# Two-layer network: phazor recurrence, attention and top-two expert mixtures

A Trainium2 kernel in raw Bass, and a series of changes to it. Each change is traced through the code, then its result is given.

The batch is cut into `G` groups of `SEQ = 2` sequences, and each group passes through three stages named `l`, `a` and `f`. Every engine runs its own program, and `plan` plays one common step order so that a pass of the loop works on stage `l` of group `i + 1`, stage `a` of group `i` and stage `f` of group `i - 1`. The sync engine loads `xin` and stores `x4`, the tensor engine fills the eight PSUM banks, the scalar engine evaluates activations, the vector engine does norms, routing and residuals, and GpSimd does powers, masks and weighting. Every group reuses the same buffers. Order between and within engines comes from semaphores that only count up, with `Signal.at(g, n)` giving the count after step `n` of group `g`.

## The inputs

The reference program's inputs, by name, type and shape:

~~~text
L0_attn_x: float32 [16, 256, 128]
L0_attn_phazor_init_re: float32 [128]
L0_attn_phazor_init_im: float32 [128]
L0_attn_phazor_angle: float32 [128]
L0_attn_ln_minus_ln_phazor_abs: float32 [128]
L0_attn_last_conv_re: float32 [128]
L0_attn_last_conv_im: float32 [128]
L0_attn_ln_phazor_scale: float32 [128]
L0_ffn_router: float32 [128, 8]
L0_ffn_experts_gate: float32 [8, 128, 64]
L0_ffn_experts_up: float32 [8, 128, 64]
L0_ffn_experts_down: float32 [8, 64, 128]
L0_ffn_shared_gate: float32 [128, 128]
L0_ffn_shared_up: float32 [128, 128]
L0_ffn_shared_down: float32 [128, 128]
L1_attn_gamma: float32 [128]
L1_attn_w_q: float32 [128, 1024]
L1_attn_w_kv: float32 [128, 2048]
L1_attn_null_kv: float32 [16, 4, 64]
L1_attn_q_scale: float32 [64]
L1_attn_k_scale: float32 [64]
L1_attn_w_out: float32 [1024, 128]
L1_ffn_router_w: float32 [128, 4]
L1_ffn_router_b: float32 [4]
L1_ffn_load_balancer: float32 [4]
L1_ffn_sw_w1: float32 [128, 512]
L1_ffn_sw_w3: float32 [128, 512]
L1_ffn_sw_w2: float32 [512, 128]
L1_ffn_me_eq_w: float32 [128, 128]
L1_ffn_me_eq_b: float32 [128]
L1_ffn_me_wv: float32 [128, 128]
L1_ffn_me_bv: float32 [128]
L1_ffn_me_wo: float32 [128, 128]
L1_ffn_me_bo: float32 [128]
L1_ffn_me_c1w: float32 [128, 256]
L1_ffn_me_c1b: float32 [256]
L1_ffn_me_c2w: float32 [256, 128]
L1_ffn_me_c2b: float32 [128]
L1_ffn_ce_syn_w: float32 [128, 128]
L1_ffn_ce_syn_b: float32 [128]
L1_ffn_ce_wv: float32 [128, 128]
L1_ffn_ce_bv: float32 [128]
L1_ffn_ce_wo: float32 [128, 128]
L1_ffn_ce_bo: float32 [128]
L1_ffn_ce_n1g: float32 [128]
L1_ffn_ce_n1b: float32 [128]
L1_ffn_ce_f1w: float32 [128, 256]
L1_ffn_ce_f1b: float32 [256]
L1_ffn_ce_f2w: float32 [256, 128]
L1_ffn_ce_f2b: float32 [128]
L1_ffn_ce_n2g: float32 [128]
L1_ffn_ce_n2b: float32 [128]
L1_ffn_ce_gen_w: float32 [128, 128]
L1_ffn_ce_gen_b: float32 [128]
L1_ffn_ml_w1: float32 [128, 512]
L1_ffn_ml_b1: float32 [512]
L1_ffn_ml_w2: float32 [512, 128]
L1_ffn_ml_b2: float32 [128]
~~~

## The kernel

This version passes the check below. Parts that the changes do not touch are left out, as marked.

~~~python
from contextlib import ExitStack
import numpy as np
from concourse import mybir
F32 = mybir.dt.float32
I32 = mybir.dt.int32
U32 = mybir.dt.uint32
ALU = mybir.AluOpType
ACT = mybir.ActivationFunctionType
AX_X = mybir.AxisListType.X
P = 128
EPS = 1e-5
TWO_PI = 6.283185307179586
ROUND = 12582912.0
class Signal:
    def __init__(self, sem, per):
        self.sem, self.per = sem, per
    def at(self, g, n=None):
        return g * self.per + (self.per if n is None else n)
class Norm:
    def __init__(self, sb, signal, name, more=0, twice=False):
        self.six = sb(name + "_six", [P, 4, 6])
        self.mv = sb(name + "_mv", [P, 4, 2])
# ... lines 23 to 27 left out
def program(nc, a, out, store_what="x4"):
    x = a["L0_attn_x"]
    B, L, D = x.shape
    SEQ = 2
    G = B // SEQ
    T = SEQ * L // P
    N = T * P
    H, DH, NULLS = 16, 64, 2
# ... lines 36 to 43 left out
    SLOPES = [start * start ** i for i in range(H)]
    MID = P // 2 - 1
    with ExitStack() as ctx:
        def sb(name, shape, dt=F32):
            return ctx.enter_context(nc.sbuf_tensor(name, shape, dt))
        def sem(name):
            return ctx.enter_context(nc.semaphore(name))
        def signal(name, per):
            return Signal(sem(name), per)
        bank = [ctx.enter_context(nc.psum_tensor(f"bank{i}", [P, 512], F32)) for i in range(8)]
        ident = sb("ident", [P, P])
# ... lines 55 to 178 left out
        me_raw = [mixed[:, 2, 128 * i:128 * i + 128] for i in range(3)]
        me_c1 = mixed[:, 2, 384:640]
        me_p1 = mixed[:, 2, 640:896]
        me_p2 = mixed[:, 3, 0:256]
        ce_raw = [mixed[:, 3, 256 + 128 * i:384 + 128 * i] for i in range(3)]
        ce_v2 = mixed[:, 3, 640:768]
        time = kT[:, 0, 0:L + 1]
        phase = kT[:, 1, 0:L + 1]
        turns = kT[:, 2, 0:L + 1]
        frac = kT[:, 3, 0:L + 1]
        rpow = kT[:, 4, 0:L + 1]
        part_a = kT[:, 5, 0:L + 1]
        part_b = kT[:, 6, 0:L + 1]
        wT = [kT[:, 7, 128 * i:128 * i + 128] for i in range(4)] + [qT[:, 7, 128 * i:128 * i + 128] for i in range(3)]
        wqT = qT[:, 0:2, :].rearrange("p a (c n) -> p (a c) n", n=P)
        colb = [qT[:, 2, 128 * i:128 * i + 128] for i in range(3)]
        row_tmp = [qT[:, 3, 128 * i:128 * i + 128] for i in range(4)]
        lb_row = qT[:, 4, 0:8]
        zraw = sb("zraw", [P, 2])
        loaded0 = sem("loaded0")
        loaded1 = sem("loaded1")
        loaded2 = sem("loaded2")
        made = sem("made")
        pool_made = sem("pool_made")
        act_made = sem("act_made")
        pe_made = sem("pe_made")
        all_set = sem("all_set")
        dve_passed = sem("dve_passed")
        pool_passed = sem("pool_passed")
        x_loaded = signal("x_loaded", 16)
        stored = signal("stored", 16)
        n_x = Norm(sb, signal, "n_x")
        n_y = Norm(sb, signal, "n_y", more=1)
        n_l = Norm(sb, signal, "n_l")
        n_d = Norm(sb, signal, "n_d", more=1)
        n_a = Norm(sb, signal, "n_a", twice=True)
        n_o = Norm(sb, signal, "n_o", more=1)
        n_m = Norm(sb, signal, "n_m")
        n_c = Norm(sb, signal, "n_c")
        n_c2 = Norm(sb, signal, "n_c2")
        n_f = Norm(sb, signal, "n_f", more=1)
        l_turned = signal("l_turned", 3)
        l_conv = signal("l_conv", 6)
        l_gain = signal("l_gain", 2)
        l_cols = signal("l_cols", 2)
        l_routed = signal("l_routed", 2)
        l_pick = signal("l_pick", 10 + 2 * T)
        l_coefd = signal("l_coefd", 1)
        l_exp = signal("l_exp", 1)
        l_gu = signal("l_gu", J0 + 1)
        l_tanh = signal("l_tanh", J0 + 1)
        l_hid = signal("l_hid", 3 * J0 + 2)
        l_down = signal("l_down", 1)
        a_kept = signal("a_kept", 1)
        a_turned = signal("a_turned", 1)
        a_cols = signal("a_cols", 1)
# ... lines 235 to 275 left out
        f_e = signal("f_e", T)
        f_eb = signal("f_eb", 2 * T)
        f_ew = signal("f_ew", T)
        def rows3(ap):
            return ap.rearrange("p (t d) -> p t d", t=T)
        LOADS2 = 50
        POOL_MADE = 8 + H + 5 + 4
        ACT_MADE = 17
        MADE_FRAC = 4 + 10
        MADE_NKSS = MADE_FRAC + 18 + T * NULLS + 1 + 9
        MADE_RAW = MADE_NKSS + 3 + 2 + 4 + 3
        MADE_PAD = MADE_RAW + 8
        MADE_V2 = MADE_PAD + 1
        block = ctx.enter_context(nc.Block())
        def order(l, m, f):
            S = []
# ... lines 292 to 316 left out
        def play(steps, S, l, m, f):
            group = {"l": l, "a": m, "f": f}
            for s in S:
                if s[0] in steps:
                    steps[s[0]](group[s[0][0]], *s[1:])
        def plan(eng, steps):
            play(steps, order(1, 0, 0), 0, None, None)
            play(steps, order(1, 1, 0), 1, 0, None)
            with eng.Fori(1, G - 1) as i:
                play(steps, order(1, 1, 1), i + 1, i, i - 1)
            play(steps, order(0, 1, 1), None, G - 1, G - 2)
            play(steps, order(0, 0, 1), None, None, G - 1)
        def known(g):
            return isinstance(g, int)
        def first(g):
            return known(g) and g == 0
        xv = x.rearrange("(g s) (b p) d -> g p (s b) d", s=SEQ, p=P)
        ov = out.rearrange("(g s) (b p) d -> g p (s b) d", s=SEQ, p=P)
        @block.sync
        def _(sp):
            def load_x(g):
                if not first(g):
                    sp.wait_ge(n_y.steps.sem, n_y.steps.at(g - 1))
                sp.dma_start(xin[:], xv[g]).then_inc(x_loaded.sem, 16)
            def store(g):
                sp.wait_ge(n_f.steps.sem, n_f.steps.at(g))
                sp.dma_start(ov[g], {"x1": x1, "x2": x2n, "x3": x3, "x4": x4}[store_what][:]).then_inc(stored.sem, 16)
            column = lambda v: v.rearrange("(p a) -> p a", a=1)
            columns = lambda v: v.rearrange("(c p) -> p c", p=P)
            row = lambda v, n=P: v.partition_broadcast(n)
            load_x(0)
            for name, v in (("lnabs", "L0_attn_ln_minus_ln_phazor_abs"), ("angle", "L0_attn_phazor_angle"),
                            ("scale", "L0_attn_ln_phazor_scale"), ("init_re", "L0_attn_phazor_init_re"),
                            ("init_im", "L0_attn_phazor_init_im"), ("last_re", "L0_attn_last_conv_re"),
                            ("last_im", "L0_attn_last_conv_im")):
                sp.dma_start(col[name], column(a[v])).then_inc(loaded0, 16)
            for dst, src in (
                (w0_router[:], a["L0_ffn_router"]),
                (w0_gate[:, 0:HID0].rearrange("p (e d) -> p e d", e=E0), a["L0_ffn_experts_gate"].rearrange("e h d -> h e d")),
                (w0_up[:, 0:HID0].rearrange("p (e d) -> p e d", e=E0), a["L0_ffn_experts_up"].rearrange("e h d -> h e d")),
                (w0_gate[:, HID0:], a["L0_ffn_shared_gate"]),
                (w0_up[:, HID0:], a["L0_ffn_shared_up"]),
                (w0_down[:, 0:J0, :], a["L0_ffn_experts_down"].rearrange("e d h -> (e d) h").rearrange("(j p) h -> p j h", p=P)),
                (w0_down[:, J0, :], a["L0_ffn_shared_down"]),
            ):
                sp.dma_start(dst, src).then_inc(loaded1, 16)
            nkv = a["L1_attn_null_kv"].rearrange("h (n two) d -> (h n) two d", two=2)
            loads = [
                (w_q[:], a["L1_attn_w_q"]), (w_kv[:], a["L1_attn_w_kv"]),
                (w_out[:], a["L1_attn_w_out"].rearrange("(c p) d -> p c d", p=P)),
                (col["gamma"], column(a["L1_attn_gamma"])),
                (vec[0:64, 14:15], column(a["L1_attn_q_scale"])), (vec[64:128, 14:15], column(a["L1_attn_q_scale"])),
                (vec[0:64, 15:16], column(a["L1_attn_k_scale"])), (vec[64:128, 15:16], column(a["L1_attn_k_scale"])),
                (qs_row, row(a["L1_attn_q_scale"], 32)), (ks_row, row(a["L1_attn_k_scale"], 32)),
                (nk_rows, nkv[:, 0, :]), (nv_rows, nkv[:, 1, :]),
                (w1_router[:, 0:E1], a["L1_ffn_router_w"]),
                (b1_router[:, 0:E1], row(a["L1_ffn_router_b"])), (lb_row[:, 0:E1], row(a["L1_ffn_load_balancer"])),
                (w_sw1[:], a["L1_ffn_sw_w1"]), (w_sw3[:], a["L1_ffn_sw_w3"]),
                (w_sw2[:], a["L1_ffn_sw_w2"].rearrange("(c p) d -> p c d", p=P)),
                (me_raw[0], a["L1_ffn_me_eq_w"]), (me_raw[1], a["L1_ffn_me_wv"]), (me_raw[2], a["L1_ffn_me_wo"]),
                (me_c1, a["L1_ffn_me_c1w"]), (w_c2[:], a["L1_ffn_me_c2w"].rearrange("(c p) d -> p c d", p=P)),
                (col["eq_b"], column(a["L1_ffn_me_eq_b"])), (col["me_bv"], column(a["L1_ffn_me_bv"])),
                (col["me_bo"], column(a["L1_ffn_me_bo"])), (c1b, columns(a["L1_ffn_me_c1b"])),
                (ce_raw[0], a["L1_ffn_ce_syn_w"]), (ce_raw[1], a["L1_ffn_ce_wv"]), (ce_raw[2], a["L1_ffn_ce_wo"]),
                (col["syn_b"], column(a["L1_ffn_ce_syn_b"])), (col["ce_bv"], column(a["L1_ffn_ce_bv"])),
                (row_tmp[0], row(a["L1_ffn_ce_bo"])), (row_tmp[1], row(a["L1_ffn_ce_f2b"])),
                (row_tmp[2], row(a["L1_ffn_ce_gen_b"])), (row_tmp[3], row(a["L1_ffn_ce_n1b"])),
                (row_g1[:], row(a["L1_ffn_ce_n1g"])),
                (col["n1g"], column(a["L1_ffn_ce_n1g"])), (col["n1b"], column(a["L1_ffn_ce_n1b"])),
                (col["n2g"], column(a["L1_ffn_ce_n2g"])), (col["n2b"], column(a["L1_ffn_ce_n2b"])),
                (w_f1[:], a["L1_ffn_ce_f1w"]), (w_f2[:], a["L1_ffn_ce_f2w"].rearrange("(c p) d -> p c d", p=P)),
                (f1b, columns(a["L1_ffn_ce_f1b"])), (w_gen[:], a["L1_ffn_ce_gen_w"]),
                (w_ml1[:], a["L1_ffn_ml_w1"]), (w_ml2[:], a["L1_ffn_ml_w2"].rearrange("(c p) d -> p c d", p=P)),
                (b_ml[:], columns(a["L1_ffn_ml_b1"])),
                (row_out[:, 1, :], row(a["L1_ffn_me_c2b"])), (row_out[:, 3, :], row(a["L1_ffn_ml_b2"])),
            ]
            for dst, src in loads:
                sp.dma_start(dst, src, allow_slow_non_contiguous=True).then_inc(loaded2, 16)
            assert len(loads) == LOADS2
            load_x(1)
            with sp.Fori(1, G - 1) as i:
                load_x(i + 1)
                store(i - 1)
            store(G - 2)
            store(G - 1)
            sp.wait_ge(stored.sem, stored.at(G - 1))
        @block.gpsimd
        def _(pool):
            n = [0]
            def made_by(i):
                n[0] += 1
                i.then_inc(pool_made, 1)
            made_by(pool.memset(ident[:], 0.0))
            made_by(pool.memset(causal[:], 1.0))
            made_by(pool.memset(sel[:], 1.0))
            made_by(pool.iota(time, pattern=[[1, L + 1]], base=0, channel_multiplier=0, allow_small_or_imprecise_dtypes=True))
            made_by(pool.iota(expert_no[:].rearrange("p t e -> p (t e)"), pattern=[[0, T], [1, 8]], base=0, channel_multiplier=0, allow_small_or_imprecise_dtypes=True))
            made_by(pool.iota(part_no[:], pattern=[[0, 1]], base=0, channel_multiplier=1, allow_small_or_imprecise_dtypes=True))
            made_by(pool.iota(par_i[:], pattern=[[0, 2]], base=0, channel_multiplier=1))
            made_by(pool.memset(minus_half[:], -0.5))
            for h in range(H):
                made_by(pool.memset(slope[:, h:h + 1], SLOPES[h]))
            made_by(pool.memset(val[:, :, :, DH], 1.0))
            made_by(pool.memset(nv_pad, 0.0))
            made_by(pool.memset(w1_router[:, E1:8], 0.0))
            made_by(pool.memset(b1_router[:, E1:8], -1e30))
            made_by(pool.memset(row_out[:, 0, :], 0.0))
            pool.wait_ge(pool_made, 3)
            made_by(pool.affine_select(out=ident[:], in_=ident[:], compare_op=ALU.not_equal, fill=1.0, base=0,
                                       pattern=[[-1, P]], channel_multiplier=1))
            made_by(pool.affine_select(out=causal[:], in_=causal[:], compare_op=ALU.is_ge, fill=0.0, base=0,
                                       pattern=[[1, P]], channel_multiplier=-1))
            made_by(pool.affine_select(out=sel[:], in_=sel[:], compare_op=ALU.is_ge, fill=0.0, base=0,
                                       pattern=[[1, HID0]], channel_multiplier=-(HID0 // E0)))
            pool.wait_ge(pool_made, n[0])
            made_by(pool.affine_select(out=sel[:], in_=sel[:], compare_op=ALU.is_ge, fill=0.0, base=HID0 // E0 - 1,
                                       pattern=[[-1, HID0]], channel_multiplier=HID0 // E0))
            assert n[0] == POOL_MADE
            pool.wait_ge(made, MADE_NKSS)
            pool.tensor_tensor(nk_ss[:, 1:2], nk_ss[:, 0:1], minus_half[0:32, 0:1], ALU.pow).then_inc(pool_made, 1)
            pool.wait_ge(pool_made, POOL_MADE + 1)
            def root(norm):
                def step(g):
                    pool.wait_ge(norm.steps.sem, norm.steps.at(g, 9))
                    pool.tensor_tensor(norm.rstd[:], norm.var[:], minus_half[:, 0:4], ALU.pow).then_inc(norm.rooted.sem, 1)
                return step
            def conv_gains(g):
                for k, w in enumerate((conv_a, conv_b)):
                    pool.wait_ge(l_conv.sem, l_conv.at(g, 3 + k))
                    pool.tensor_tensor(conv[:, k, :].rearrange("p (s t) -> p s t", s=SEQ),
                                       conv[:, 2 + k, :].rearrange("p (s t) -> p s t", s=SEQ),
                                       w[:].unsqueeze(1).to_broadcast([P, SEQ, L]), ALU.mult).then_inc(l_gain.sem, 1)
            def keep_x2(g):
                if not first(g):
                    pool.wait_ge(n_o.steps.sem, n_o.steps.at(g - 1))
                pool.wait_ge(n_d.steps.sem, n_d.steps.at(g))
                pool.sem_inc(pool_passed, 1)
                pool.tensor_copy(x2[:], x2n[:]).then_inc(a_kept.sem, 1)
                root(n_a)(g)
            def norms(g, t):
                for k in range(2):
                    pool.wait_ge(a_ss.sem, a_ss.at(g, 6 * t + 3 * (k + 1)))
                    pool.tensor_tensor(rnorm[:, k, t, :], sumsq[:, k, :], minus_half[:], ALU.pow).then_inc(a_root.sem, 1)
            def mask(g, h):
                pool.wait_ge(a_exp.sem, a_exp.at(g, 2 * h + 1))
                pd = rows3(p_diag[:, h % 2, :])
                pool.tensor_tensor(pd, pd, causal[:].unsqueeze(1).to_broadcast([P, T, P]), ALU.mult).then_inc(a_mask.sem, 1)
            def ce_residual(g):
                root(n_c)(g)
            def ce_residual2(g):
                pool.wait_ge(n_c.steps.sem, n_c.steps.at(g))
                pool.tensor_tensor(ce_res, ce_rows, row_g1[:].unsqueeze(1).to_broadcast([P, T, D]), ALU.mult).then_inc(f_res.sem, 1)
                pool.wait_ge(f_res.sem, f_res.at(g, 1))
                pool.tensor_tensor(ce_res, ce_res, row_res[:].unsqueeze(1).to_broadcast([P, T, D]), ALU.add).then_inc(f_res.sem, 1)
            def weigh(g, t):
                pool.wait_ge(f_eb.sem, f_eb.at(g, 2 * t + 1))
                pool.tensor_tensor(mix_e, mix_e, pick1[:, 0, t, 0:E1].unsqueeze(2).to_broadcast([P, E1, D]),
                                   ALU.mult).then_inc(f_ew.sem, 1)
            plan(pool, {
                "l_stats": root(n_x), "l_scan": conv_gains, "l_back": root(n_y), "l_res": root(n_l), "l_down": root(n_d),
                "a_stats": keep_x2, "a_proj": norms, "a_scores": mask, "a_out": root(n_o),
                "f_stats": root(n_m), "f_ce": ce_residual, "f_ce_apply": ce_residual2, "f_ce2": root(n_c2),
                "f_out": weigh, "f_end_stats": root(n_f),
            })
        @block.scalar
        def _(act):
            n = [0]
            def made_by(i):
                n[0] += 1
                i.then_inc(act_made, 1)
# ... lines 487 to 519 left out
            def to_cols(g):
                act.wait_ge(l_turned.sem, l_turned.at(g, 3))
                act.activation(xlT[:], bank[6][:], ACT.Copy).then_inc(l_cols.sem, 1)
            def exps0(g):
                act.wait_ge(l_pick.sem, l_pick.at(g, 2 + 2 * T))
                act.activation(exp0[:], exp0[:], ACT.Exp).then_inc(l_exp.sem, 1)
            def coef_cols(g):
                act.wait_ge(l_routed.sem, l_routed.at(g, 2))
                act.activation(coef0T[:], bank[7][0:E0, :], ACT.Copy).then_inc(l_cols.sem, 1)
            def tanh_l(g, j):
                act.wait_ge(l_gu.sem, l_gu.at(g, j + 1))
                act.activation(tanh0[:], bank[4][:], ACT.Tanh, scale=0.5).then_inc(l_tanh.sem, 1)
            def a_apply(g):
                act.wait_ge(a_turned.sem, a_turned.at(g))
                act.activation(xaT[:], bank[0][:], ACT.Copy).then_inc(a_cols.sem, 1)
            ITEM_BANK = (2, 3, 0, 1)
            def squares(g, t):
                for k in range(4):
# ... lines 538 to 540 left out
                    elif t:
                        act.wait_ge(a_ss.sem, a_ss.at(g, 6 * t - 2 + k))
                    elif not first(g):
                        act.wait_ge(a_ss.sem, a_ss.at(g - 1, 6 * T - 2 + k))
                    act.activation(square[:, k % 2, :], bank[ITEM_BANK[k]][:], ACT.Square).then_inc(a_sq.sem, 1)
# ... lines 546 to 559 left out
            def null_exps(g):
                act.wait_ge(a_nullc.sem, a_nullc.at(g, 3))
                act.activation(null_p[:], null_s[:], ACT.Exp).then_inc(a_nexp.sem, 1)
# ... lines 563 to 577 left out
            def f_apply(g):
                act.wait_ge(f_turned.sem, f_turned.at(g))
                act.activation(xmT[:], bank[4][:], ACT.Copy).then_inc(f_cols.sem, 1)
            def f_route(g):
                act.wait_ge(f_pick.sem, f_pick.at(g, 2 + 2 * T))
                act.activation(gap1[:], gap1[:], ACT.Tanh, scale=0.5).then_inc(f_gap.sem, 1)
            def f_sw(g, j):
                act.wait_ge(f_gu.sem, f_gu.at(g, j + 1))
                act.activation(tanh1, bank[4][:], ACT.Tanh, scale=0.5).then_inc(f_tanh.sem, 1)
            def f_me_(g, j):
                act.wait_ge(f_me.sem, f_me.at(g, j + 1))
                act.activation(hid_me[j], bank[7][:], ACT.Gelu, bias=b_me[:, j:j + 1]).then_inc(f_meg.sem, 1)
            def f_ml_(g, j):
                act.wait_ge(f_ml.sem, f_ml.at(g, j + 1))
                act.activation(hid_ml[j], bank[4 + j % 2][:], ACT.Gelu, bias=b_ml[:, j:j + 1]).then_inc(f_mlg.sem, 1)
            def f_ce_apply(g):
                act.wait_ge(f_ce.sem, f_ce.at(g, 2))
                act.activation(ce_T, bank[6][:], ACT.Copy).then_inc(f_cec.sem, 1)
            def f_relu_(g, j):
                act.wait_ge(f_r.sem, f_r.at(g, j + 1))
                act.activation(hid_relu[j], bank[6 + j][:], ACT.Relu, bias=b_f1[:, j:j + 1]).then_inc(f_relu.sem, 1)
            def f_ce2_apply(g):
                act.wait_ge(f_gT.sem, f_gT.at(g))
                act.activation(ce_T, bank[6][:], ACT.Copy).then_inc(f_cec.sem, 1)
# ... lines 602 to 609 left out
        def _(dve):
            n = [0]
            def link(i):
                n[0] += 1
                i.then_inc(made, 1)
                dve.wait_ge(made, n[0])
            V = nc.vector
# ... lines 617 to 679 left out
            assert n[0] == MADE_RAW, n[0]
            dve.wait_ge(act_made, 7)
            for c in range(8):
                link(V.tensor_copy(nv_pad[:, c, 4 * c:4 * c + 4], nv_zT[:, 4 * c:4 * c + 4]))
            assert n[0] == MADE_PAD
            dve.wait_ge(pe_made, 6)
            link(V.tensor_tensor(ce_v2, bank[5][:, 0:P], ident[:], ALU.add))
            assert n[0] == MADE_V2
            dve.wait_ge(pe_made, 10)
            link(V.tensor_copy(w_ce[:], bank[2][:, 0:P]))
            link(V.tensor_tensor(row_ce[:], bank[2][:, P:2 * P], row_tmp[0], ALU.add))
            link(V.tensor_tensor(row_out[:, 2, :], bank[2][:, 2 * P:3 * P], row_tmp[2], ALU.add))
            link(V.tensor_tensor(row_res[:], row_tmp[1], row_tmp[3], ALU.add))
            link(V.tensor_tensor(b_me[:], bank[3][:, 0:2], c1b, ALU.add))
            link(V.tensor_tensor(b_f1[:], bank[3][:, 2:4], f1b, ALU.add))
            link(V.tensor_copy(w_nk[:], bank[3][:, 8:8 + H * NULLS]))
            link(V.tensor_copy(w_nv[:], bank[4][0:H * NULLS, 256:256 + P]))
            link(V.tensor_scalar(w_f1[:], w_f1[:], col["n1g"], None, ALU.mult))
            link(V.tensor_scalar(w_gen[:], w_gen[:], col["n2g"], None, ALU.mult))
            dve.wait_ge(act_made, ACT_MADE)
            V.memset(zero_col[:], 0.0).then_inc(all_set, 1)
            dve.wait_ge(all_set, 1)
            def stats(norm, g, tile):
                s = norm.steps
                for t in range(T):
                    V.bn_stats(norm.six[:, t, :], tile(t)).then_inc(s.sem, 1)
                dve.wait_ge(s.sem, s.at(g, 4))
                dve.sem_inc(dve_passed, 1)
                for t in range(T):
                    V.bn_aggr(norm.mv[:, t, :], norm.six[:, t, :]).then_inc(s.sem, 1)
                dve.wait_ge(s.sem, s.at(g, 8))
                V.tensor_scalar(norm.var[:], norm.mv[:, :, 1], norm.scale, norm.add, ALU.mult, ALU.add).then_inc(s.sem, 1)
            def apply(norm, g, dst, tile):
                dve.wait_ge(norm.rooted.sem, norm.rooted.at(g))
                for t in range(T):
                    V.tensor_scalar(dst[:, t, :], tile(t), norm.mv[:, t, 0:1], norm.rstd[:, t:t + 1],
                                    ALU.subtract, ALU.mult).then_inc(norm.steps.sem, 1)
            def add_residual(norm, g, dst, normed, res):
                dve.wait_ge(norm.steps.sem, norm.steps.at(g, 13))
                V.tensor_tensor(dst[:], normed[:], res[:], ALU.add).then_inc(norm.steps.sem, 1)
            def l_stats(g):
                dve.wait_ge(x_loaded.sem, x_loaded.at(g))
                stats(n_x, g, lambda t: xin[:, t, :])
            def l_apply(g):
                apply(n_x, g, xn, lambda t: xin[:, t, :])
                dve.wait_ge(l_turned.sem, l_turned.at(g, 1))
                for k, w in enumerate((cos_t, sin_t)):
                    V.tensor_tensor(conv[:, k, :].rearrange("p (s t) -> p s t", s=SEQ),
                                    bank[6][:].rearrange("p (s t) -> p s t", s=SEQ),
                                    w[:, 0:L].unsqueeze(1).to_broadcast([P, SEQ, L]), ALU.mult).then_inc(l_conv.sem, 1)
                for k in range(2):
                    dve.wait_ge(l_conv.sem, l_conv.at(g, 1 + k))
                    V.tensor_tensor_scan(conv[:, 2 + k, :], decay_row[:], conv[:, k, :], 0.0, ALU.mult, ALU.add).then_inc(l_conv.sem, 1)
            def l_back(g):
                dve.wait_ge(l_gain.sem, l_gain.at(g))
                V.tensor_tensor(conv[:, 0, :], conv[:, 0, :], conv[:, 1, :], ALU.add).then_inc(l_conv.sem, 1)
                dve.wait_ge(l_conv.sem, l_conv.at(g, 5))
                V.tensor_tensor(conv[:, 0, :].rearrange("p (s t) -> p s t", s=SEQ),
                                conv[:, 0, :].rearrange("p (s t) -> p s t", s=SEQ),
                                conv_c[:].unsqueeze(1).to_broadcast([P, SEQ, L]), ALU.add).then_inc(l_conv.sem, 1)
                dve.wait_ge(l_turned.sem, l_turned.at(g, 2))
                stats(n_y, g, lambda t: bank[6][:, t * P:(t + 1) * P])
            def l_res(g):
                apply(n_y, g, xn, lambda t: bank[6][:, t * P:(t + 1) * P])
                add_residual(n_y, g, x1, xn, xin)
                dve.wait_ge(n_y.steps.sem, n_y.steps.at(g))
                stats(n_l, g, lambda t: x1[:, t, :])
            def l_norm(g):
                apply(n_l, g, xn, lambda t: x1[:, t, :])
            def l_route(g):
                s = l_pick
                dve.wait_ge(l_routed.sem, l_routed.at(g, 1))
                V.tensor_copy(logit0[:], bank[7][:, 0:T * 8].rearrange("p (t e) -> p t e", e=8)).then_inc(s.sem, 1)
                dve.wait_ge(s.sem, s.at(g, 1))
                dve.sem_inc(dve_passed, 1)
                for t in range(T):
                    V.max(top0[:, t, :], logit0[:, t, :]).then_inc(s.sem, 1)
                dve.wait_ge(s.sem, s.at(g, 1 + T))
                dve.sem_inc(dve_passed, 1)
                for t in range(T):
                    V.max_index(idx0[:, t, :], top0[:, t, :], logit0[:, t, :]).then_inc(s.sem, 1)
                V.tensor_tensor(exp0[:], top0[:], top0[:, :, 0:1].to_broadcast([P, T, 8]), ALU.subtract).then_inc(s.sem, 1)
            def l_coef(g):
                s = l_pick
                k = 2 + 2 * T
                dve.wait_ge(s.sem, s.at(g, k))
                V.tensor_copy(idf0[:], idx0[:, :, 0:2]).then_inc(s.sem, 1)
                dve.wait_ge(l_exp.sem, l_exp.at(g))
                V.tensor_reduce(sum0[:], exp0[:], AX_X, ALU.add).then_inc(s.sem, 1)
                dve.wait_ge(s.sem, s.at(g, k + 2))
                V.reciprocal(sum0[:], sum0[:]).then_inc(s.sem, 1)
                for j in range(2):
                    V.tensor_tensor(pick0[:, j, :, :], expert_no[:], idf0[:, :, j:j + 1].to_broadcast([P, T, 8]), ALU.is_equal).then_inc(s.sem, 1)
                dve.wait_ge(s.sem, s.at(g, k + 3))
                V.tensor_tensor(prob0[:], exp0[:, :, 0:2], sum0[:].unsqueeze(2).to_broadcast([P, T, 2]), ALU.mult).then_inc(s.sem, 1)
                dve.wait_ge(s.sem, s.at(g, k + 6))
                for j in range(2):
                    V.tensor_tensor(pick0[:, j, :, :], pick0[:, j, :, :], prob0[:, :, j:j + 1].to_broadcast([P, T, 8]), ALU.mult).then_inc(s.sem, 1)
                dve.wait_ge(s.sem, s.at(g, k + 8))
                V.tensor_tensor(pick0[:, 0, :, :], pick0[:, 0, :, :], pick0[:, 1, :, :], ALU.add).then_inc(l_coefd.sem, 1)
            def l_chunk(g, j):
                s = l_hid
                b = 3 * j
                dve.wait_ge(l_tanh.sem, l_tanh.at(g, j + 1))
                V.scalar_tensor_tensor(out=hid0[:, j, :], in0=tanh0[:], scalar=1.0, in1=bank[4][:], op0=ALU.add, op1=ALU.mult).then_inc(s.sem, 1)
                dve.wait_ge(s.sem, s.at(g, b + 1))
# ... lines 786 to 789 left out
            def l_down_(g):
                dve.wait_ge(l_down.sem, l_down.at(g))
                stats(n_d, g, lambda t: bank[7][:, t * P:(t + 1) * P])
            def l_end(g):
                apply(n_d, g, xn, lambda t: bank[7][:, t * P:(t + 1) * P])
                if not first(g):
                    dve.wait_ge(a_kept.sem, a_kept.at(g - 1))
                add_residual(n_d, g, x2n, xn, x1)
            def a_stats(g):
                dve.wait_ge(n_d.steps.sem, n_d.steps.at(g))
                stats(n_a, g, lambda t: x2n[:, t, :])
            def a_apply(g):
                apply(n_a, g, xa, lambda t: x2n[:, t, :])
            def a_null(g):
                dve.wait_ge(a_nulls.sem, a_nulls.at(g))
                V.tensor_copy(null_s[:], bank[3][:, 0:T * H * NULLS].rearrange("p (t h n) -> p t h n", h=H, n=NULLS)).then_inc(a_nullc.sem, 1)
            def a_sums(g, t):
                s = a_ss
                for k in range(2):
                    for j in range(2):
                        dve.wait_ge(a_sq.sem, a_sq.at(g, 4 * t + 2 * k + j + 1))
                        if j == 0 and (t or not first(g)):
                            dve.wait_ge(a_root.sem, a_root.at(g, 2 * t + k - 1))
                        V.tensor_reduce(sumsq[:, k, 8 * j:8 * j + 8], square[:, j, :].rearrange("p (h d) -> p h d", d=DH),
# ... lines 814 to 816 left out
            ITEM_BANK = (2, 3, 0, 1)
# ... lines 818 to 847 left out
            def a_out_(g):
                dve.wait_ge(a_out.sem, a_out.at(g))
                stats(n_o, g, lambda t: bank[3][:, t * P:(t + 1) * P])
            def a_end(g):
                apply(n_o, g, xa, lambda t: bank[3][:, t * P:(t + 1) * P])
                dve.wait_ge(a_kept.sem, a_kept.at(g))
                add_residual(n_o, g, x3, xa, x2)
            def f_stats(g):
                dve.wait_ge(n_o.steps.sem, n_o.steps.at(g))
                stats(n_m, g, lambda t: x3[:, t, :])
            def f_apply(g):
                apply(n_m, g, x4m, lambda t: x3[:, t, :])
            def f_ce_(g):
                dve.wait_ge(f_ce.sem, f_ce.at(g, 1))
                V.tensor_tensor(ce_rows, rows3(bank[6][:]), row_ce[:].unsqueeze(1).to_broadcast([P, T, D]), ALU.add).then_inc(f_ced.sem, 1)
                dve.wait_ge(f_ced.sem, f_ced.at(g, 1))
                stats(n_c, g, lambda t: ce_rows[:, t, :])
            def f_ce_apply(g):
                apply(n_c, g, ce_rows, lambda t: ce_rows[:, t, :])
            def f_ce2(g):
                dve.wait_ge(f_ce.sem, f_ce.at(g, 3))
                dve.wait_ge(f_res.sem, f_res.at(g))
                V.tensor_tensor(ce_rows, rows3(bank[6][:]), ce_res, ALU.add).then_inc(f_ced.sem, 1)
                dve.wait_ge(f_ced.sem, f_ced.at(g, 2))
                stats(n_c2, g, lambda t: ce_rows[:, t, :])
            def f_ce2_apply(g):
                apply(n_c2, g, ce_rows, lambda t: ce_rows[:, t, :])
            def f_route(g):
                s = f_pick
                dve.wait_ge(f_routed.sem, f_routed.at(g))
                V.tensor_tensor(logit1[:], bank[7][:, 0:T * 8].rearrange("p (t e) -> p t e", e=8),
                                b1_router[:].unsqueeze(1).to_broadcast([P, T, 8]), ALU.add).then_inc(s.sem, 1)
                dve.wait_ge(s.sem, s.at(g, 1))
                dve.sem_inc(dve_passed, 1)
                for t in range(T):
                    V.max(top1[:, t, :], logit1[:, t, :]).then_inc(s.sem, 1)
                dve.wait_ge(s.sem, s.at(g, 1 + T))
                dve.sem_inc(dve_passed, 1)
                for t in range(T):
                    V.max_index(idx1[:, t, :], top1[:, t, :], logit1[:, t, :]).then_inc(s.sem, 1)
                V.tensor_tensor(gap1[:], top1[:, :, 1], top1[:, :, 0], ALU.subtract).then_inc(s.sem, 1)
            def f_pick_(g):
                s = f_pick
                k = 2 + 2 * T
                dve.wait_ge(s.sem, s.at(g, k))
                V.tensor_copy(idf1[:], idx1[:, :, 0:2]).then_inc(s.sem, 1)
                dve.wait_ge(f_gap.sem, f_gap.at(g))
                V.tensor_scalar(wt1[:, :, 0], gap1[:], -0.5, 0.5, ALU.mult, ALU.add).then_inc(s.sem, 1)
                V.tensor_scalar(wt1[:, :, 1], gap1[:], 0.5, 0.5, ALU.mult, ALU.add).then_inc(s.sem, 1)
                dve.wait_ge(s.sem, s.at(g, k + 1))
                for j in range(2):
                    V.tensor_tensor(pick1[:, j, :, :], expert_no[:], idf1[:, :, j:j + 1].to_broadcast([P, T, 8]), ALU.is_equal).then_inc(s.sem, 1)
                dve.wait_ge(s.sem, s.at(g, k + 5))
                for j in range(2):
                    V.tensor_tensor(pick1[:, j, :, :], pick1[:, j, :, :], wt1[:, :, j:j + 1].to_broadcast([P, T, 8]), ALU.mult).then_inc(s.sem, 1)
                dve.wait_ge(s.sem, s.at(g, k + 7))
                V.tensor_tensor(pick1[:, 0, :, :], pick1[:, 0, :, :], pick1[:, 1, :, :], ALU.add).then_inc(f_coefd.sem, 1)
            def f_sw(g, j):
                s = f_hid
                dve.wait_ge(f_tanh.sem, f_tanh.at(g, j + 1))
                V.scalar_tensor_tensor(out=hid_sw[j], in0=tanh1, scalar=1.0, in1=bank[4][:], op0=ALU.add, op1=ALU.mult).then_inc(s.sem, 1)
                dve.wait_ge(s.sem, s.at(g, 2 * j + 1))
                V.tensor_tensor(hid_sw[j], hid_sw[j], bank[5][:], ALU.mult).then_inc(s.sem, 1)
            def f_out(g, t):
                dve.wait_ge(f_e.sem, f_e.at(g, t + 1))
                if t:
                    dve.wait_ge(f_eb.sem, f_eb.at(g, 2 * t))
                V.tensor_tensor(mix_e, bank[4 + t][:].rearrange("p (e d) -> p e d", e=E1), row_out[:], ALU.add).then_inc(f_eb.sem, 1)
                dve.wait_ge(f_ew.sem, f_ew.at(g, t + 1))
                V.tensor_reduce(x4m[:, t, :], mix_e.rearrange("p e d -> p d e"), AX_X, ALU.add).then_inc(f_eb.sem, 1)
            def f_end_stats(g):
                dve.wait_ge(f_eb.sem, f_eb.at(g))
                stats(n_f, g, lambda t: x4m[:, t, :])
            def f_end(g):
                apply(n_f, g, x4m, lambda t: x4m[:, t, :])
                if not first(g):
                    dve.wait_ge(stored.sem, stored.at(g - 1))
                add_residual(n_f, g, x4, x4m, x3)
            plan(dve, {
                "l_stats": l_stats, "l_apply": l_apply, "l_back": l_back, "l_res": l_res, "l_norm": l_norm,
                "l_route": l_route, "l_coef": l_coef, "l_chunk": l_chunk, "l_down": l_down_, "l_end": l_end,
                "a_stats": a_stats, "a_apply": a_apply, "a_null": a_null, "a_proj": a_sums, "a_turn": a_units,
                "a_nexp": a_nexp_, "a_mix": a_mixes, "a_out": a_out_, "a_end": a_end,
                "f_stats": f_stats, "f_apply": f_apply, "f_route": f_route, "f_pick": f_pick_, "f_ce": f_ce_,
                "f_ce_apply": f_ce_apply, "f_ce2": f_ce2, "f_ce2_apply": f_ce2_apply, "f_sw": f_sw, "f_out": f_out,
                "f_end_stats": f_end_stats, "f_end": f_end,
            })
        @block.tensor
        def _(pe):
            mm = nc.tensor.matmul
            def turn(dst, src):
                for t in range(4):
                    last = nc.tensor.transpose(dst[:, t * P:(t + 1) * P], src(t), ident[:])
                return last
            pe.wait_ge(pool_made, POOL_MADE)
            pe.wait_ge(made, MADE_RAW)
            nc.tensor.transpose(bank[0][:, 0:32], nk_z, ident[0:32, 0:32])
            nc.tensor.transpose(bank[0][:, 32:64], nv_z, ident[0:32, 0:32]).then_inc(pe_made, 1)
            turn(bank[1], lambda t: w_q[:, t * P:(t + 1) * P]).then_inc(pe_made, 1)
            turn(bank[2], lambda t: w_q[:, (4 + t) * P:(5 + t) * P]).then_inc(pe_made, 1)
            for i in range(3):
                last = nc.tensor.transpose(bank[3][:, i * P:(i + 1) * P], me_raw[i], ident[:])
            last.then_inc(pe_made, 1)
            for i in range(2):
# ... lines 952 to 976 left out
            last.then_inc(pe_made, 1)
            pe.wait_ge(all_set, 1)
            def l_apply(g):
                pe.wait_ge(n_x.steps.sem, n_x.steps.at(g))
                turn(bank[6], lambda t: xn[:, t, :]).then_inc(l_turned.sem, 1)
            def l_back(g):
                pe.wait_ge(l_conv.sem, l_conv.at(g))
                turn(bank[6], lambda t: conv[:, 0, t * P:(t + 1) * P]).then_inc(l_turned.sem, 1)
            def l_norm(g):
                pe.wait_ge(n_l.steps.sem, n_l.steps.at(g))
                turn(bank[6], lambda t: xn[:, t, :]).then_inc(l_turned.sem, 1)
# ... lines 988 to 1014 left out
            def a_apply(g):
                pe.wait_ge(n_a.steps.sem, n_a.steps.at(g))
                turn(bank[0], lambda t: xa[:, t, :]).then_inc(a_turned.sem, 1)
# ... lines 1018 to 1022 left out
            ITEM_BANK = (2, 3, 0, 1)
# ... lines 1024 to 1035 left out
            def a_turn_(g, t):
                for k in range(4):
                    pe.wait_ge(a_unit.sem, a_unit.at(g, 4 * t + k + 1))
                    turn(bank[ITEM_BANK[k]], lambda c: unit[:, k, c * P:(c + 1) * P]).then_inc(a_turn.sem, 1)
# ... lines 1040 to 1091 left out
            def f_apply(g):
                pe.wait_ge(n_m.steps.sem, n_m.steps.at(g))
                turn(bank[4], lambda t: x4m[:, t, :]).then_inc(f_turned.sem, 1)
# ... lines 1095 to 1099 left out
            def f_ce_(g):
                for t in range(T):
                    last = mm(bank[6][:, t * P:(t + 1) * P], xmT[:, t * P:(t + 1) * P], w_ce[:], start=True, stop=True)
                last.then_inc(f_ce.sem, 1)
# ... lines 1104 to 1124 left out
            def f_ce_apply(g):
                pe.wait_ge(n_c.steps.sem, n_c.steps.at(g))
                turn(bank[6], lambda t: ce_rows[:, t, :]).then_inc(f_ce.sem, 1)
# ... lines 1128 to 1140 left out
            def f_ce2_apply(g):
                pe.wait_ge(n_c2.steps.sem, n_c2.steps.at(g))
                turn(bank[6], lambda t: ce_rows[:, t, :]).then_inc(f_gT.sem, 1)
            def f_out(g, t):
                ts = slice(t * P, (t + 1) * P)
                if t == 0:
                    pe.wait_ge(f_mlg.sem, f_mlg.at(g))
                    pe.wait_ge(f_meg.sem, f_meg.at(g))
                    pe.wait_ge(f_cec.sem, f_cec.at(g))
                out_b = bank[4 + t]
                for j in range(J1):
                    mm(out_b[:, 0:P], hid_sw[j][:, ts], w_sw2[:, j, :], start=(j == 0), stop=(j == J1 - 1))
                for j in range(2):
                    mm(out_b[:, P:2 * P], hid_me[j][:, ts], w_c2[:, j, :], start=(j == 0), stop=(j == 1))
                mm(out_b[:, 2 * P:3 * P], ce_T[:, ts], w_gen[:], start=True, stop=True)
                for j in range(J1):
                    last = mm(out_b[:, 3 * P:], hid_ml[j][:, ts], w_ml2[:, j, :], start=(j == 0), stop=(j == J1 - 1))
                last.then_inc(f_e.sem, 1)
# ... lines 1159 to 1166 left out
def build(nc, inputs, store_what="x4"):
    arrays, args = {}, {}
    for name, value in inputs.items():
        v = np.ascontiguousarray(value)
        arrays[f"in_{name}"] = v
        args[name] = nc.dram_tensor(f"in_{name}", v.shape, mybir.dt.from_np(v.dtype), kind="ExternalInput").ap()
    out = nc.dram_tensor("out_0", inputs["L0_attn_x"].shape, F32, kind="ExternalOutput").ap()
# ... lines 1174 to 1183 left out
~~~

## The check

Each version is built for the chip and then run in the instruction-level simulator with its race detector on. The run must end, and the outputs must be finite and agree with the reference within bounds. A version can fail by a data race (a PSUM bank conflict among them), a semaphore race, a deadlock, NaN or inf, wrong values, a read of memory that it has not written, or a refusal by the build. The simulator fills memory that was never written with NaN and refuses most reads of bytes that still belong to an earlier tile.

## Change 1, to the kernel above

~~~diff
--- before.py
+++ after.py
@@ -344,6 +344,7 @@
             column = lambda v: v.rearrange("(p a) -> p a", a=1)
             columns = lambda v: v.rearrange("(c p) -> p c", p=P)
             row = lambda v, n=P: v.partition_broadcast(n)
+            sp.sem_inc(stored.sem, stored.per)
             load_x(0)
             for name, v in (("lnabs", "L0_attn_ln_minus_ln_phazor_abs"), ("angle", "L0_attn_phazor_angle"),
                             ("scale", "L0_attn_ln_phazor_scale"), ("init_re", "L0_attn_phazor_init_re"),
~~~

The change adds `stored.per` to `stored.sem` at the start of the sync program and leaves every wait on that semaphore as it was. Two things are to be checked: whether the wait for `stored.at(g - 1)` in `f_end` keeps `add_residual` from writing `x4` before the store of group `g - 1` has read it, and whether the sync program's final wait covers `store(G - 1)`.

`store(g)` reads `x4` by DMA and adds 16 to `stored.sem` on completion. With 16 added at the start, store 0 takes the count from 16 to 32. In group 1 `f_end` waits for `stored.at(0)`, which is 16, and `sp.sem_inc(stored.sem, stored.per)` alone supplies that. The other waits in `f_end`, `norm.rooted.at(g)` in `apply` and `norm.steps.at(g, 13)` in `add_residual`, count steps of GpSimd and of the vector engine on `n_f` and say nothing of the DMA. The vector engine may thus write `x4` for group 1 while store 0 is still reading group 0 from it. In general the wait's count is that of the stores up to g - 2, one store too few.

The final wait asks for `stored.at(G - 1)`, which is 16G, out of a total of 16 + 16G. Stores 0 to G - 2 and the initial 16 already reach it, so `store(G - 1)` is not covered either. That second fault lies at the end of the program, and the unordered write of `x4` in group 1 is met before it.

Verdict: it fails with a data race.

Result: the version failed with a data race.

~~~text
RaceCondition: Single-core race (core 0)
WRITE(x4) without proper synchronization with prior op READ(x4) that updates stored to 32, but this WRITE only waited on stored >= 0. The prior op is SDMA packets on HWDGE queue of SP (qSPDynamicHW) engines 0,1,2,3,4,5,6,7,8,9,10,11,12,13,14,15 (#67 on engine 0).
Prior Instruction I-148 :  SP DMACopy out=[dt.float32@out_0_set:R[SP_tmp_146][[128, 128], [16384, 4], [1, 128]], R64[SP_bcreg1_lo:SP_bcreg1_hi]] in=[dt.float32@x4_set:[[512, 128], [128, 4], [1, 128]], R64[SP_bcreg1_lo:SP_bcreg1_hi]] queue=qSPDynamicHW mode=Copy oob_is_err=True cce_op=AluOpType.bypass single_packet=False ant_dge_precooked=True  update:S[stored]+=16
[cut]
~~~

## Change 2, to the kernel above

~~~diff
--- before.py
+++ after.py
@@ -920,8 +920,7 @@
                 stats(n_f, g, lambda t: x4m[:, t, :])
             def f_end(g):
                 apply(n_f, g, x4m, lambda t: x4m[:, t, :])
-                if not first(g):
-                    dve.wait_ge(stored.sem, stored.at(g - 1))
+                dve.wait_ge(stored.sem, stored.at(g))
                 add_residual(n_f, g, x4, x4m, x3)
             plan(dve, {
                 "l_stats": l_stats, "l_apply": l_apply, "l_back": l_back, "l_res": l_res, "l_norm": l_norm,
~~~

The change makes `f_end` wait for `stored.at(g)` in every group, where it waited for `stored.at(g - 1)`, a count that group 0 meets at once. Two things are to be checked: whether `add_residual` overwrites `x4` only after the store of group `g - 1` has read it, and whether `stored.sem` can reach `stored.at(g)` before group `g` makes its last increment of `n_f.steps`.

`stored.sem` starts at 0 and each store adds 16 on completion, so `stored.at(g)`, which is 16(g + 1), stands for stores 0 to g. That count includes the store of group g - 1, so an `add_residual` that got past the wait would not overwrite `x4` too early.

For group g, `stats` makes 4 + 4 + 1 increments of `n_f.steps`, `apply` makes 4, and `add_residual` makes the fourteenth after the new wait. Take group 0. The vector engine has made 13 and stands at `dve.wait_ge(stored.sem, stored.at(g))`, needing 16 while the semaphore is 0. The sync engine gets through `load_x(2)`, since group 1's `n_y` steps were played before the loop, and reaches `store(0)`. There `sp.wait_ge(n_f.steps.sem, n_f.steps.at(g))` needs the full 14 and sees 13.

The fourteenth step stands behind the vector engine's wait, and the 16 that would release it come from the DMA behind the sync engine's wait. Neither engine can move, so the first group never finishes.

Verdict: it deadlocks.

Result: the version deadlocked.

~~~text
DeadlockException: Deadlock detected!
simulate(): machine quiescent with 30 timeline(s) still parked — deadlock:
  Core 0: DVE waits for SP, SP waits for DVE.
  The program has branches, so an instruction said to be still to come may never run.
  Core 0: DVE is stuck at I-2695 (RegisterAlu, just before kernel.py:719): stored (Sem111) is 0 and must be >= 16. SP I-147 (DMACopy, kernel.py:343) would add 16, but comes 1 instruction after I-5937, where SP is stuck; 2 more instructions would add to it.
  Core 0: SP is stuck at I-5937 (FusedRegOps, just before kernel.py:343): n_f_steps (Sem130) is 13 and must be >= 14. DVE I-2668 (BNStats, kernel.py:705) adds 1 on each pass of its loop,
~~~

## Change 3, to the kernel above

~~~diff
--- before.py
+++ after.py
@@ -344,6 +344,7 @@
             column = lambda v: v.rearrange("(p a) -> p a", a=1)
             columns = lambda v: v.rearrange("(c p) -> p c", p=P)
             row = lambda v, n=P: v.partition_broadcast(n)
+            sp.sem_inc(stored.sem, stored.per)
             load_x(0)
             for name, v in (("lnabs", "L0_attn_ln_minus_ln_phazor_abs"), ("angle", "L0_attn_phazor_angle"),
                             ("scale", "L0_attn_ln_phazor_scale"), ("init_re", "L0_attn_phazor_init_re"),
@@ -399,7 +400,7 @@
                 store(i - 1)
             store(G - 2)
             store(G - 1)
-            sp.wait_ge(stored.sem, stored.at(G - 1))
+            sp.wait_ge(stored.sem, stored.at(G))
         @block.gpsimd
         def _(pool):
             n = [0]
@@ -920,8 +921,7 @@
                 stats(n_f, g, lambda t: x4m[:, t, :])
             def f_end(g):
                 apply(n_f, g, x4m, lambda t: x4m[:, t, :])
-                if not first(g):
-                    dve.wait_ge(stored.sem, stored.at(g - 1))
+                dve.wait_ge(stored.sem, stored.at(g))
                 add_residual(n_f, g, x4, x4m, x3)
             plan(dve, {
                 "l_stats": l_stats, "l_apply": l_apply, "l_back": l_back, "l_res": l_res, "l_norm": l_norm,
~~~

The change adds `stored.per` to `stored.sem` at the start of the sync program, makes `f_end` wait for `stored.at(g)` in every group, and ends the sync program on `stored.at(G)`. Two things are to be checked: whether each `f_end` wait is met exactly when the store of group `g - 1` has landed, and whether the final wait is reachable and covers `store(G - 1)`.

The sync program adds 16 before its first DMA, and each of the `G` stores adds 16 on completion. `stored.at(g)` is 16(g + 1), or 16 + 16g, which is the initial amount plus g whole stores. When `f_end(g)` waits, only stores 0 to g - 1 can have been issued, since `store(g)` waits for `n_f.steps.at(g)` and the last of those steps is the `add_residual` behind this wait. Every one of the 16g store increments is therefore needed, and the wait is met exactly when the store of group g - 1 has landed and finished reading `x4`. In group 0 the initial 16 meets it with no store at all, so the first `add_residual` goes on and releases `store(0)`.

The closing wait is `stored.at(G)`, which is 16(G + 1). The initial 16 and `G` stores of 16 give exactly that number, so it is reachable. It also leaves no increment to spare, so it cannot be met until all 16 of `store(G - 1)` have arrived and the last write to `out` is complete.

Verdict: it passes the check.

Result: the version passed the check.
